# A change to a kernel

A Trainium2 kernel in Tile for eight cores. Each change is traced through the code before it is run; then its result is given, and at the end why.

## The inputs

From the reference program:

~~~python
kernel_name = 'mk_xattn_ffn_d2_seqx_r4_84fd2f'
~~~

The reference program's inputs, by name, type and shape, before any split over the cores:

~~~text
x: bfloat16 [8, 256, 256]
ctx_1024: bfloat16 [8, 256, 256]
L0_xattn_ifgate_w: bfloat16 [16, 768]
L0_xattn_ifgate_b: bfloat16 [16]
L0_xattn_outnorm_w: bfloat16 [256]
L0_ffn_w1: bfloat16 [1024, 256]
L0_ffn_b1: bfloat16 [1024]
L0_ffn_w2: bfloat16 [256, 1024]
L0_ffn_b2: bfloat16 [256]
L1_ffn_Wg: bfloat16 [256, 8]
L1_ffn_bg: bfloat16 [8]
L1_ffn_W1: bfloat16 [8, 256, 1024]
L1_ffn_b1: bfloat16 [8, 1024]
L1_ffn_W2: bfloat16 [8, 1024, 256]
L1_ffn_b2: bfloat16 [8, 256]
~~~

## The kernel

This version passes the check below. Parts that the changes do not touch are left out, as marked.

~~~python
import numpy as np
from contextlib import ExitStack
from concourse import bass, mybir
from concourse.masks import make_identity
F32 = mybir.dt.float32
BF = mybir.dt.bfloat16
H16 = mybir.dt.float16
ACT = mybir.ActivationFunctionType
OP = mybir.AluOpType
AX = mybir.AxisListType
MESH = ("core_a", "core_b", "hbm")
NEG = -30000.0
MAGIC = 1536.0
LOGF = float(np.log(np.float32(1.0 - 10 * 1e-8)))
SC = float(1.0 / np.sqrt(32.0))
LNEXP = "natural_log_exp_and_others"
def input_shard_spec():
    return {"x": (MESH, None, None), "ctx_1024": (MESH, None, None)}
def kernel(tc, ins, outs):
    nc = tc.nc
    V, S, T, G, Y = nc.vector, nc.scalar, nc.tensor, nc.gpsimd, nc.sync
    out = outs[0]
    with ExitStack() as es:
        cst = es.enter_context(tc.tile_pool(name="cst", bufs=1))
        wrk = es.enter_context(tc.tile_pool(name="wrk", bufs=1))
        rot = es.enter_context(tc.tile_pool(name="rot", bufs=2))
        psm = es.enter_context(tc.tile_pool(name="psm", bufs=5, space=bass.MemoryType.PSUM))
        psp = es.enter_context(tc.tile_pool(name="psp", bufs=2, space=bass.MemoryType.PSUM))
        psw = es.enter_context(tc.tile_pool(name="psw", bufs=1, space=bass.MemoryType.PSUM))
        pwarm = psw.tile([128, 512], F32, name="pwarm")
        def warm(n, w=512):
            for _ in range(n):
                T.matmul(pwarm[:, 0:w], lhsT=onesB[:], rhs=onesB[:, 0:1].to_broadcast([128, w]), start=True, stop=True)
        def bank(dt=F32, pool=None):
            n = 512 if dt == F32 else 1024
            return (pool or psm).tile([128, n], dt, tag="b", name="bk")
        def pbank(dt=F32):
            return bank(dt, psp)
        def after(inst):
            return tc.issue_after(getattr(inst, "ins", inst))
        acl = S.preload_act_table_set(LNEXP)
        x_in = cst.tile([128, 2, 256], BF, name="x_in")
        cx = cst.tile([128, 2, 258], BF, name="cx")
        ifw = cst.tile([128, 768], BF, name="ifw")
        V.memset(ifw[:].bitcast(F32), 0.0)
        ifb = cst.tile([1, 16], BF, name="ifb")
        w1n = cst.tile([128, 8, 256], BF, name="w1n")
        rows = cst.tile([1, 2, 256], BF, name="rows")
        w2n = cst.tile([128, 2, 1024], BF, name="w2n")
        b1r = cst.tile([128, 1024], BF, name="b1r")
        wg = cst.tile([128, 2, 8], BF, name="wg")
        bg = cst.tile([1, 8], BF, name="bg")
        mb1 = cst.tile([128, 8, 8], BF, name="mb1")
        mb2 = cst.tile([128, 256], BF, name="mb2")
        W1 = cst.tile([128, 8, 2, 1024], BF, name="W1")
        W2 = cst.tile([128, 8, 8, 256], BF, name="W2")
        Y.dma_start(out=x_in[:], in_=ins["x"][0].rearrange("(n p) d -> p n d", p=128))
        Y.dma_start(out=ifw[0:16, :], in_=ins["L0_xattn_ifgate_w"][:, :])
        Y.dma_start(out=cx[:, :, 0:256], in_=ins["ctx_1024"][0].rearrange("(n p) d -> p n d", p=128))
        Y.dma_start(out=ifb[:], in_=ins["L0_xattn_ifgate_b"].rearrange("(o f) -> o f", o=1))
        Y.dma_start(out=w1n[:], in_=ins["L0_ffn_w1"].rearrange("(n p) d -> p n d", p=128))
        Y.dma_start(out=rows[:, 0, :], in_=ins["L0_xattn_outnorm_w"].rearrange("(o f) -> o f", o=1))
        Y.dma_start(out=rows[:, 1, :], in_=ins["L0_ffn_b2"].rearrange("(o f) -> o f", o=1))
        Y.dma_start(out=w2n[:], in_=ins["L0_ffn_w2"].rearrange("(n p) d -> p n d", p=128))
        Y.dma_start(out=wg[:], in_=ins["L1_ffn_Wg"].rearrange("(n p) e -> p n e", p=128))
        Y.dma_start(out=bg[:], in_=ins["L1_ffn_bg"].rearrange("(o e) -> o e", o=1))
        with nc.allow_non_contiguous_dma(reason="small bias"):
            Y.dma_start(out=mb1[:], in_=ins["L1_ffn_b1"].rearrange("e (p j) -> p e j", j=8))
        ms = ExitStack()
        ms.enter_context(tc.manual_schedule(engines={mybir.EngineType.PE, mybir.EngineType.Activation, mybir.EngineType.DVE, mybir.EngineType.Pool}))
        onesf = cst.tile([128, 128], F32, name="onesf")
        V.memset(onesf[:], 1.0)
        onesb = cst.tile([1, 128], BF, name="onesb")
        V.memset(onesb[:], 1.0)
        idf = cst.tile([128, 128], F32, name="idf")
        G.affine_select(out=idf[:], in_=onesf[:], pattern=[[-1, 128]], base=0, channel_multiplier=1,
                        compare_op=OP.is_equal, fill=0.0)
        idb = cst.tile([128, 128], BF, name="idb")
        V.tensor_copy(idb[:], idf[:])
        utri = cst.tile([128, 128], H16, name="utri")
        G.affine_select(out=utri[:], in_=onesf[:], pattern=[[1, 128]], base=0, channel_multiplier=-1,
                        compare_op=OP.is_ge, fill=0.0)
        def cbias(v, name):
            t = cst.tile([128, 1], F32, name=name)
            V.memset(t[:], v)
            return t
# ... lines 87 to 90 left out
        KS = float(np.sqrt(32e-6))
        ebd = cbias(5e-5 / SC * KS, "ebd")
        ebm = cbias(float(-np.log(SC)), "ebm")
        idh = cst.tile([128, 128], H16, name="idh")
        V.tensor_copy(idh[:], idf[:])
        onesh = cst.tile([128, 128], H16, name="onesh")
        V.tensor_copy(onesh[:], onesf[:])
        onesB = cst.tile([128, 128], BF, name="onesB")
        V.tensor_copy(onesB[:], onesf[:])
        sel = cst.tile([128, 8], H16, name="sel")
        V.tensor_tensor(out=sel[:], in0=idh[:, 0:8], in1=idh[:, 64:72], op=OP.add)
        gspT = wrk.tile([128, 256], H16, name="gspT")
        G.memset(gspT[:].bitcast(F32), 0.0)
        G.memset(gspT[32:64, :], -1.0)
        R = cst.tile([128, 8, 256], H16, name="R")
        def rsel(q):
            S.copy(R[:, q * 2:q * 2 + 2, :], sel[:, q * 2:q * 2 + 2].unsqueeze(2).to_broadcast([128, 2, 256]))
        rsel(0)
        rsel(1)
        Gt = wrk.tile([128, 256], H16, name="Gt")
        G.memset(Gt[:].bitcast(F32), 0.0)
        kZ = cst.tile([128, 8, 256], BF, name="kZ")
        G.memset(kZ[:].rearrange("p a b -> p (a b)").bitcast(F32), 0.0)
        mk = cst.tile([128, 256], H16, name="mk")
        G.memset(mk[:].bitcast(F32), 0.0)
        G.affine_select(out=mk[:], in_=mk[:], pattern=[[1, 256]], base=0, channel_multiplier=-1,
                        compare_op=OP.is_ge, fill=NEG)
        nbig = cst.tile([8, 256], F32, name="nbig")
        G.memset(nbig[:], -3e38)
        va = cst.tile([128, 2, 8, 33], BF, name="va")
        G.memset(va[:, :, :, 32:33], 1.0)
        G.tensor_copy(va[:, :, :, 0:32], cx[:, :, 0:256].rearrange("p n (h d) -> p n h d", h=8))
        cT = cst.tile([128, 2, 256], BF, name="cT")
        cTf = cT[:].rearrange("p a b -> p (a b)")
        def kz(p, eng):
            eng.tensor_copy(kZ[p * 32:p * 32 + 32].rearrange("q (c h) s -> q c h s", c=2)[:, :, p, :], cT[p * 32:p * 32 + 32])
        iar = wrk.tile([128, 256], BF, name="iar")
        G.memset(iar[:].bitcast(F32), 0.0)
        G.memset(b1r[:].bitcast(F32), 0.0)
        G.memset(mb2[:].bitcast(F32), 0.0)
        G.memset(cx[:, :, 256:258], 1.0)
        gwb = wrk.tile([128, 2, 128], BF, name="gwb")
        G.memset(gwb[:].rearrange("p a b -> p (a b)").bitcast(F32), 0.0)
        dti = cst.tile([128, 256], F32, name="dti")
        G.iota(dti[:], pattern=[[1, 256]], base=0, channel_multiplier=-1, allow_small_or_imprecise_dtypes=True)
        for e in range(4):
            Y.dma_start(out=W1[:, e], in_=ins["L1_ffn_W1"][e].rearrange("(n p) f -> p n f", p=128))
            Y.dma_start(out=W2[:, e], in_=ins["L1_ffn_W2"][e].rearrange("(p j) d -> p j d", j=8))
        Y.dma_start(out=b1r[0:1, :], in_=ins["L0_ffn_b1"].rearrange("(o f) -> o f", o=1))
        Y.dma_start(out=b1r[64:65, :], in_=ins["L0_ffn_b1"].rearrange("(o f) -> o f", o=1))
        Y.dma_start(out=mb2[0:8, :], in_=ins["L1_ffn_b2"][:, :])
        for e in range(4, 8):
            Y.dma_start(out=W1[:, e], in_=ins["L1_ffn_W1"][e].rearrange("(n p) f -> p n f", p=128))
            Y.dma_start(out=W2[:, e], in_=ins["L1_ffn_W2"][e].rearrange("(p j) d -> p j d", j=8))
        def small(nm, n=1, dt=F32):
            return wrk.tile([128, n], dt, name=nm)
        class N:
            pass
        ter = cst.tile([128, 2, 2048], BF, name="ter")
        def ternary(wn, nm_, slot, idx, dsts):
# ... lines 151 to 153 left out
            o.be = cst.tile([128, 1], F32, name=nm_ + "be")
            o.ib = cst.tile([128, 1], F32, name=nm_ + "ib")
            cs = cst.tile([128, 1], F32, name=nm_ + "cs")
            def absv(eng=V):
                U16 = mybir.dt.uint16
                eng.tensor_scalar(out=o.ter.bitcast(U16), in0=fl.bitcast(U16), scalar1=0x7FFF, scalar2=None, op0=OP.bitwise_and)
            def colsum():
                o.pt = pbank()
                for q in range(16):
                    T.matmul(o.pt[:, 0:1], lhsT=o.ter[:, q * 128:(q + 1) * 128], rhs=onesB[:, 0:1], start=(q == 0), stop=(q == 15))
            def csum(eng):
                (S.copy if eng is S else V.tensor_copy)(cs[:], o.pt[:, 0:1])
            def total():
                T.matmul(o.pt[:, 1:2], lhsT=onesf[:], rhs=cs[:], start=True, stop=True)
            def beta():
                V.tensor_scalar(out=o.be[:], in0=o.pt[:, 1:2], scalar1=1.0 / 262144.0, scalar2=1e-5, op0=OP.mult, op1=OP.max)
                V.reciprocal(o.ib[:], o.be[:])
            def rnd(eng):
                eng.tensor_scalar(out=o.ter, in0=fl, scalar1=o.ib[:], scalar2=192.0, op0=OP.mult, op1=OP.add)
            def clip(eng):
                eng.tensor_scalar(out=o.ter, in0=o.ter, scalar1=193.0, scalar2=191.0, op0=OP.min, op1=OP.max)
            def tr(q):
                pt = pbank(BF)
                for j in range(8):
                    T.transpose(pt[:, j * 128:(j + 1) * 128], o.ter[:, idx(q, j)], idb[:])
                return pt
            def ev(q, h, pt, eng):
                d, src = dsts(q * 2 + h), pt[:, h * 512:(h + 1) * 512]
                if eng is S:
                    S.activation(out=d, in_=src, func=ACT.Copy, bias=-192.0)
                else:
                    V.tensor_scalar(out=d, in0=src, scalar1=-192.0, scalar2=None, op0=OP.add)
            o.csum, o.absv, o.colsum, o.total, o.beta, o.rnd, o.clip, o.tr, o.ev = csum, absv, colsum, total, beta, rnd, clip, tr, ev
            return o
        w1T = cst.tile([128, 2, 1024], BF, name="w1T")
        w2T = cst.tile([128, 8, 256], BF, name="w2T")
        gain = cst.tile([128, 256], F32, name="gain")
        b2b = cst.tile([128, 256], F32, name="b2b")
        def frows():
            pb = pbank()
            T.matmul(pb[:, :], lhsT=onesb[:], rhs=rows[:].rearrange("o a b -> o (a b)"), start=True, stop=True)
            S.activation(out=gain[:], in_=pb[:, 0:256], func=ACT.Identity, bias=one1[:])
            S.copy(b2b[:], pb[:, 256:512])
        def i1(k, f):
            return slice(f * 256 + k * 128, f * 256 + k * 128 + 128)
        def i2(q, j):
            ft, dh = q * 4 + j // 2, j % 2
            return slice(dh * 1024 + ft * 128, dh * 1024 + ft * 128 + 128)
        t1 = ternary(w1n, "w1", 0, i1, lambda q: w1T[:, q // 2, (q % 2) * 512:(q % 2) * 512 + 512])
        t2 = ternary(w2n, "w2", 1, i2, lambda q: w2T[:, q * 2:(q + 1) * 2, :].rearrange("p a b -> p (a b)"))
        kf = cst.tile([128, 2, 256], BF, name="kf")
        dec = cst.tile([128, 256], F32, name="dec")
        pk = cst.tile([128, 512], F32, name="pk")
        mvA = wrk.tile([128, 2, 2], F32, name="mvA")
        stA = wrk.tile([128, 2, 6], F32, name="stA")
        xn = wrk.tile([128, 2, 256], BF, name="xnA")
        for t in range(2):
            V.bn_stats(out=stA[:, t, :], in_=x_in[:, t, :])
        for t in range(2):
            V.bn_aggr(out=mvA[:, t, :], in_=stA[:, t, :])
        rsA = small("rsA", 2)
        S.activation(out=rsA[:], in_=mvA[:, :, 1], func=ACT.Ln, bias=e5[:], scale=1.0)
        S.activation(out=rsA[:], in_=rsA[:], func=ACT.Exp, scale=-0.5)
        warm(2)
        pw = pbank(BF)
        for k in range(6):
            T.transpose(pw[:, k * 128:(k + 1) * 128], ifw[:, k * 128:(k + 1) * 128], idb[:])
        ifT = cst.tile([128, 6, 16], BF, name="ifT")
        S.copy(ifT[:], pw[:, 0:768].rearrange("p (k g) -> p k g", k=6)[:, :, 0:16])
        pc = bank(BF)
        for c in range(2):
            for s in range(2):
                T.transpose(pc[:, c * 256 + s * 128: c * 256 + s * 128 + 128], cx[:, s, c * 128:(c + 1) * 128], idb[:])
        for t in range(2):
            V.tensor_scalar(out=xn[:, t, :], in0=x_in[:, t, :], scalar1=mvA[:, t, 0:1], scalar2=rsA[:, t:t + 1], op0=OP.subtract, op1=OP.mult)
        S.copy(cTf, pc[:, 0:512])
        rsel(2)
        rsel(3)
        kz(1, G)
        kz(3, G)
        warm(2, 256)
        pq = bank(BF)
        for t in range(2):
            for c in range(2):
                T.transpose(pq[:, c * 256 + t * 128:c * 256 + t * 128 + 128], xn[:, t, c * 128:(c + 1) * 128], idb[:])
        qT = wrk.tile([128, 2, 256], BF, name="qT")
        V.tensor_copy(qT[:].rearrange("p a b -> p (a b)"), pq[:, 0:512])
        kz(0, V)
        kz(2, V)
        G.tensor_scalar(out=pk[:], in0=cTf, scalar1=0.0, scalar2=None, op0=OP.max)
        warm(2, 256)
        pg = pbank()
        for t in range(2):
            sl = slice(t * 128, (t + 1) * 128)
            o = pg[:, t * 16:t * 16 + 16]
            T.matmul(o, lhsT=onesb[:], rhs=ifb[:], start=True, stop=False)
            for i, (k, c) in enumerate([(2, 0), (4, 0), (3, 1), (5, 1)]):
                T.matmul(o, lhsT=cT[:, c, sl], rhs=ifT[:, k, :], start=False, stop=False)
            for c in range(2):
                T.matmul(o, lhsT=qT[:, c, sl], rhs=ifT[:, c, :], start=False, stop=(c == 1))
        r = wrk.tile([128, 2, 16], F32, name="r")
        S.activation(out=r[:].rearrange("p a b -> p (a b)"), in_=pg[:, 0:32], func=ACT.Exp, scale=2.0 / 15.0)
        groups = [([0, 1], 0), ([2, 3], 0), ([4, 5], 0), ([6, 7], 0), ([0, 1, 2, 3], 1), ([4, 5, 6, 7], 1)]
        scs = [wrk.tile([128, 512], BF, name=f"sc{gi}") for gi in range(6)]
        pscs = {}
        def score(gi):
            heads, s = groups[gi]
            w = 256 if s == 0 else 128
            psc = bank()
            psv = psc[:].rearrange("p (h w) -> p h w", w=w)
            for i, h in enumerate(heads):
                T.matmul(psv[:, i, :], lhsT=kZ[:, h, s * 128:(s + 1) * 128], rhs=qT[:, h // 4, 256 - w:256], start=True, stop=True)
            pscs[gi] = psc
        def sc_ev(gi, eng):
            (S.copy if eng is S else V.tensor_copy)(scs[gi][:], pscs[gi][:])
        V.tensor_scalar(out=r[:], in0=r[:], scalar1=1.0, scalar2=None, op0=OP.add)
        V.reciprocal(r[:], r[:])
        warm(1, 256)
        score(0)
        score(1)
        warm(2, 256)
        sc_ev(0, S)
        ef = wrk.tile([128, 2, 8], F32, name="ef")
        S.activation(out=ef[:], in_=r[:, :, 8:16], func=ACT.Exp, scale=30.0, bias=mg15[:])
        L = wrk.tile([128, 2, 8], F32, name="L")
        S.activation(out=L[:], in_=ef[:], func=ACT.Ln, bias=one1[:], scale=1.0)
        ig = wrk.tile([128, 2, 8], F32, name="ig")
        V.tensor_scalar(out=ig[:], in0=r[:, :, 0:8], scalar1=-30.0, scalar2=15.0, op0=OP.mult, op1=OP.add)
        t1.absv()
        score(2)
        Lh = wrk.tile([128, 2, 2, 8], H16, name="Lh")
        V.tensor_copy(Lh[:, 0], L[:])
        V.tensor_tensor(out=Lh[:, 1], in0=L[:], in1=Lh[:, 0], op=OP.subtract)
        sc_ev(1, S)
        t1.colsum()
        warm(2, 256)
        pcs = pbank()
        for i in range(2):
            T.matmul(pcs[:, 0:8], lhsT=utri[:], rhs=Lh[:, i, 0, :], start=(i == 0), stop=(i == 1))
        for i in range(2):
            T.matmul(pcs[:, 8:16], lhsT=onesh[:], rhs=Lh[:, i, 0, :], start=(i == 0), stop=False)
        for i in range(2):
            T.matmul(pcs[:, 8:16], lhsT=utri[:], rhs=Lh[:, i, 1, :], start=False, stop=(i == 1))
        score(3)
        sc_ev(2, S)
        gs = wrk.tile([128, 2, 8], F32, name="gs")
        V.tensor_tensor(out=gs[:].rearrange("p a b -> p (a b)"), in0=ig[:].rearrange("p a b -> p (a b)"), in1=pcs[:, 0:16], op=OP.add)
        csb = wrk.tile([128, 2, 8], F32, name="csb")
        S.copy(csb[:].rearrange("p a b -> p (a b)"), pcs[:, 0:16])
        t2.absv()
        pgt = pbank()
        for t in range(2):
            T.transpose(pgt[0:8, t * 128:(t + 1) * 128], gs[:, t, :], idf[:])
        pgu = bank()
        for t in range(2):
            T.transpose(pgu[0:8, t * 128:(t + 1) * 128], gs[:, t, :], idf[:])
        score(4)
        S.copy(gspT[0:8, :], pgu[0:8, 0:256])
        V.tensor_tensor_scan(out=Gt[0:8, :], data0=pgt[0:8, 0:256], data1=nbig[:], initial=-3e38, op0=OP.max, op1=OP.max)
        sc_ev(3, S)
        sc_ev(4, S)
        V.tensor_tensor(out=gspT[64:72, :], in0=pgu[0:8, 0:256], in1=gspT[0:8, :], op=OP.subtract)
        score(5)
        t1.csum(S)
        sc_ev(5, S)
        def gd(h):
            V.tensor_scalar(out=R[32:40, h, :], in0=Gt[0:8, :], scalar1=idf[0:8, h:h + 1], scalar2=None, op0=OP.mult)
        for h in range(4):
            gd(h)
        sTs = []
        pas = {}
        def arg_mask(gi):
            heads, s = groups[gi]
            w = 256 if s == 0 else 128
            nh = len(heads)
            pa = bank()
            T.matmul(pa[:].rearrange("p (h w) -> p h w", w=w), lhsT=idh[:], rhs=mk[:, 0:w].unsqueeze(1).to_broadcast([128, nh, w]), start=True, stop=False)
            pas[gi] = pa
        def arg(gi):
            heads, s = groups[gi]
            w = 256 if s == 0 else 128
            T.matmul(pas[gi][:].rearrange("p (h w) -> p h w", w=w), lhsT=gspT[:, s * 128:(s + 1) * 128],
                     rhs=R[:, heads[0]:heads[-1] + 1, 256 - w:256], start=False, stop=True)
        for gi in range(4):
            arg_mask(gi)
        arg(0)
        t1.total()
        for gi, (heads, s) in enumerate(groups):
            w = 256 if s == 0 else 128
            if gi < 2:
                gd(gi * 2 + 4)
                gd(gi * 2 + 5)
            if gi == 0:
                t1.beta()
                t1.rnd(G)
            if gi == 3:
                t2.beta()
                t2.rnd(G)
            D = rot.tile([128, 512], BF, tag="D", name="D", bufs=3)
            S.activation(out=D[:], in_=pas[gi][:], func=ACT.Exp)
            if gi < 5:
                arg(gi + 1)
            if gi < 2:
                arg_mask(gi + 4)
            sT = wrk.tile([128, len(heads), w], BF, name=f"sT{gi}")
            V.tensor_tensor(out=sT[:].rearrange("p a b -> p (a b)"), in0=scs[gi][:], in1=D[:], op=OP.mult)
            sTs.append(sT)
            if gi == 0:
                t2.colsum()
                t2.csum(S)
            if gi == 1:
                t2.total()
        frows()
        pgn = pbank(H16)
        for t in range(2):
            T.transpose(pgn[:, t * 128:(t + 1) * 128], Gt[:, t * 128:(t + 1) * 128], idh[:])
        nm = wrk.tile([128, 2, 8], F32, name="nm")
        V.tensor_tensor(out=nm[:], in0=csb[:], in1=pgn[:, 0:256].rearrange("p (a b) -> p a b", a=2)[:, :, 0:8], op=OP.subtract)
        em = wrk.tile([128, 2, 8], F32, name="em")
        S.activation(out=em[:], in_=nm[:], func=ACT.Exp, bias=ebm[:], scale=1.0)
        t1.clip(V)
        t2.clip(V)
        x1 = wrk.tile([128, 2, 256], F32, name="x1")
        pvs = []
        for t in range(2):
            po = bank()
            pv = po[:, 0:264].rearrange("p (h d) -> p h d", d=33)
            for h in range(8):
                T.matmul(pv[:, h, :], lhsT=sTs[h // 2][:, h % 2, t * 128:(t + 1) * 128], rhs=va[:, 0, h, :], start=True, stop=(t == 0))
                if t == 1:
                    T.matmul(pv[:, h, :], lhsT=sTs[4 + h // 4][:, h % 4, :], rhs=va[:, 1, h, :], start=False, stop=True)
            pvs.append(pv)
        sq = wrk.tile([128, 2, 8, 32], F32, name="sqA")
        og = wrk.tile([128, 2, 8, 32], F32, name="ogA")
        d = wrk.tile([128, 2, 8], F32, name="dA")
        ss = wrk.tile([128, 2, 8], F32, name="ssA")
        wt = [t1.tr(0), t1.tr(1)]
        for t in range(2):
            pv = pvs[t]
            S.activation(out=sq[:, t], in_=pv[:, :, 0:32], func=ACT.Square)
            V.scalar_tensor_tensor(out=d[:, t], in0=pv[:, :, 32], scalar=-1.0, in1=em[:, t, :], op0=OP.mult, op1=OP.max)
        for t in range(2):
            V.tensor_tensor(out=d[:, t], in0=d[:, t], in1=pvs[t][:, :, 32], op=OP.max)
        S.activation(out=d[:], in_=d[:], func=ACT.Square, scale=KS, bias=ebd[:])
        t1.ev(0, 0, wt[0], S)
        for t in range(2):
            V.tensor_reduce(out=ss[:, t], in_=sq[:, t], axis=AX.X, op=OP.add)
        V.tensor_tensor(out=ss[:], in0=ss[:], in1=d[:], op=OP.add)
        S.activation(out=ss[:], in_=ss[:], func=ACT.Ln, scale=1.0 / 32.0)
        S.activation(out=ss[:], in_=ss[:], func=ACT.Exp, scale=-0.5)
        t1.ev(0, 1, wt[0], S)
        t1.ev(1, 0, wt[1], S)
        t1.ev(1, 1, wt[1], S)
        wt = [t2.tr(0), t2.tr(1)]
        warm(4)
        t2.ev(0, 0, wt[0], S)
        for t in range(2):
            V.tensor_tensor(out=og[:, t], in0=pvs[t][:, :, 0:32], in1=gain[:].rearrange("p (h d) -> p h d", d=32), op=OP.mult)
        for t in range(2):
            V.tensor_tensor(out=og[:, t], in0=og[:, t], in1=ss[:, t].unsqueeze(2).to_broadcast([128, 8, 32]), op=OP.mult)
            V.tensor_tensor(out=x1[:, t, :], in0=og[:, t].rearrange("p h d -> p (h d)"), in1=x_in[:, t, :], op=OP.add)
        def stats2(x, nm):
            st = wrk.tile([128, 2, 6], F32, name=nm + "st")
            mv = wrk.tile([128, 2, 2], F32, name=nm + "mv")
            for t in range(2):
                V.bn_stats(out=st[:, t, :], in_=x[:, t, :])
            for t in range(2):
                V.bn_aggr(out=mv[:, t, :], in_=st[:, t, :])
            return mv
        x1b = wrk.tile([128, 2, 256], F32, name="x1b")
        xc = wrk.tile([128, 2, 256], F32, name="xc")
        MB, cB, kB, ab, iab, icB, lnB = (wrk.tile([128, 2], F32, name=n) for n in ("MB", "cB", "kB", "abB", "iab", "icB", "lnB"))
        q1 = wrk.tile([128, 2, 256], H16, name="q1")
        q1T = wrk.tile([128, 2, 2, 128], BF, name="q1T")
        for t in range(2):
            G.tensor_tensor(out=x1b[:, t, :], in0=x1[:, t, :], in1=b2b[:], op=OP.add)
        mv = stats2(x1, "B")
        S.activation(out=lnB[:], in_=mv[:, :, 1], func=ACT.Ln, scale=1.0 + 1e-5, bias=e10[:])
        S.activation(out=icB[:], in_=lnB[:], func=ACT.Exp, scale=0.5)
        S.activation(out=cB[:], in_=lnB[:], func=ACT.Exp, scale=-0.5)
        S.activation(out=pk[:], in_=pk[:], func=ACT.Ln, bias=one1[:], scale=1.0)
        t2.ev(0, 1, wt[0], S)
        t2.ev(1, 0, wt[1], S)
        t2.ev(1, 1, wt[1], S)
        S.preload_act_table_set("gelu_and_others")
        warm(4)
        for t in range(2):
            V.tensor_scalar(out=xc[:, t, :], in0=x1[:, t, :], scalar1=mv[:, t, 0:1], scalar2=None, op0=OP.subtract)
        for t in range(2):
            V.tensor_reduce(out=MB[:, t:t + 1], in_=xc[:, t, :], axis=AX.X, op=OP.max, apply_absolute_value=True)
        V.tensor_scalar(out=MB[:], in0=MB[:], scalar1=1e-10, scalar2=1.0 / 127.0, op0=OP.max, op1=OP.mult)
        V.reciprocal(kB[:], MB[:])
        for t in range(2):
            V.tensor_scalar(out=q1[:, t, :], in0=xc[:, t, :], scalar1=kB[:, t:t + 1], scalar2=MAGIC, op0=OP.mult, op1=OP.add)
        V.scalar_tensor_tensor(out=iab[:], in0=kB[:], scalar=t1.ib[:], in1=icB[:], op0=OP.mult, op1=OP.mult)
        V.scalar_tensor_tensor(out=ab[:], in0=MB[:], scalar=t1.be[:], in1=cB[:], op0=OP.mult, op1=OP.mult)
        p1 = bank(H16)
        for t in range(2):
            for k in range(2):
                T.transpose(p1[:, t * 256 + k * 128:t * 256 + (k + 1) * 128], q1[:, t, k * 128:(k + 1) * 128], idh[:])
        pr = pbank()
        for t in range(2):
            T.transpose(pr[0:1, t * 128:(t + 1) * 128], iab[:, t:t + 1], idf[:])
        for t in range(2):
            V.tensor_scalar(out=q1T[:, t].rearrange("p a b -> p (a b)"), in0=p1[:, t * 256:(t + 1) * 256], scalar1=-MAGIC, scalar2=None, op0=OP.add)
        S.copy(iar[0:1, :], pr[0:1, 0:256])
        V.tensor_tensor(out=iar[64:65, :], in0=pr[0:1, 0:256], in1=iar[0:1, :], op=OP.subtract)
        V.scalar_tensor_tensor(out=pk[:], in0=cTf, scalar=0.0, in1=pk[:], op0=OP.min, op1=OP.add)
        hh = wrk.tile([128, 2, 1024], F32, name="hh")
        am = wrk.tile([128, 2, 2], F32, name="am")
        sqa = wrk.tile([128, 2, 2], F32, name="sqa")
        phs = []
        for t in range(2):
            for n in range(2):
                ph = bank()
                for k in range(2):
                    T.matmul(ph[:], lhsT=q1T[:, t, k, :], rhs=w1T[:, k, n * 512:(n + 1) * 512], start=(k == 0), stop=False)
                phs.append(ph)
            for n in range(2):
                T.matmul(phs[t * 2 + n][:], lhsT=iar[:, t * 128:(t + 1) * 128], rhs=b1r[:, n * 512:(n + 1) * 512], start=False, stop=True)
        warm(6)
        M2, s2, c2, k2_, ab2 = (wrk.tile([128, 2], F32, name=n) for n in ("M2", "s2", "c2", "k2", "ab2"))
        q2 = wrk.tile([128, 2, 1024], H16, name="q2")
        x2 = wrk.tile([128, 2, 256], F32, name="x2")
        q2T = wrk.tile([128, 2, 8, 128], BF, name="q2T")
        jkb = wrk.tile([128, 1024], BF, name="jkb")
        C2 = float(1e-5 * np.sqrt(1e-5))
        def amax(t, n):
            V.tensor_reduce(out=am[:, t, n:n + 1], in_=hh[:, t, n * 512:(n + 1) * 512], axis=AX.X, op=OP.max, apply_absolute_value=True)
        def mx(t, i):
            c1 = slice(t, t + 1)
            if i == 0:
                V.tensor_tensor(out=M2[:, c1], in0=am[:, t, 0:1], in1=am[:, t, 1:2], op=OP.max)
            elif i == 1:
                V.tensor_scalar(out=M2[:, c1], in0=M2[:, c1], scalar1=C2, scalar2=1.0 / 127.0, op0=OP.max, op1=OP.mult)
            else:
                V.reciprocal(k2_[:, c1], M2[:, c1])
        def quant(t):
            V.tensor_scalar(out=q2[:, t], in0=hh[:, t], scalar1=k2_[:, t:t + 1], scalar2=MAGIC, op0=OP.mult, op1=OP.add)
            p2 = bank(H16)
            for j in range(8):
                T.transpose(p2[:, j * 128:(j + 1) * 128], q2[:, t, j * 128:(j + 1) * 128], idh[:])
            return p2
        def qev(t, h, p2):
            V.tensor_scalar(out=q2T[:, t, h * 4:h * 4 + 4].rearrange("p a b -> p (a b)"), in0=p2[:, h * 512:(h + 1) * 512], scalar1=-MAGIC, scalar2=None, op0=OP.add)
        for t in range(2):
            for n in range(2):
                S.activation(out=hh[:, t, n * 512:(n + 1) * 512], in_=phs[t * 2 + n][:], func=ACT.Gelu, scale=ab[:, t:t + 1])
        for t in range(2):
            S.activation(out=jkb[:], in_=hh[:, t, :], func=ACT.Square, accum_out=s2[:, t:t + 1])
        S.preload_act_table_set(LNEXP)
        S.activation(out=c2[:], in_=s2[:], func=ACT.Ln, scale=1.0 / 1024.0, bias=e5[:])
        S.activation(out=c2[:], in_=c2[:], func=ACT.Exp, scale=-0.5)
        amax(0, 0)
        amax(0, 1)
# ... lines 509 to 516 left out
        mx(1, 2)
        warm(2)
        p2b = quant(1)
        qev(0, 0, p2a)
        qev(0, 1, p2a)
        qev(1, 0, p2b)
        S.activation(out=q2T[:, 1, 4:8].rearrange("p a b -> p (a b)"), in_=p2b[:, 512:1024], func=ACT.Copy, bias=-MAGIC)
        V.scalar_tensor_tensor(out=ab2[:], in0=M2[:], scalar=t2.be[:], in1=c2[:], op0=OP.mult, op1=OP.mult)
        pys = []
        for t in range(2):
            py = bank()
            for j in range(8):
                T.matmul(py[:, 0:256], lhsT=q2T[:, t, j, :], rhs=w2T[:, j, :], start=(j == 0), stop=(j == 7))
# ... lines 530 to 534 left out
        S.activation(out=dec[:], in_=dti[:], func=ACT.Exp, scale=LOGF)
        G.affine_select(out=dec[:], in_=dec[:], pattern=[[1, 256]], base=0, channel_multiplier=-1,
                        compare_op=OP.is_ge, fill=0.0)
        S.activation(out=kf[:].rearrange("p a b -> p (a b)"), in_=pk[:], func=ACT.Exp, scale=5.0)
        qf = wrk.tile([128, 2, 2, 128], BF, name="qf")
        rs_ = small("rsC", 2)
        x3 = wrk.tile([128, 2, 256], F32, name="x3")
        mv = stats2(x2, "C")
        S.activation(out=rs_[:], in_=mv[:, :, 1], func=ACT.Ln, bias=e5[:], scale=1.0)
        S.activation(out=rs_[:], in_=rs_[:], func=ACT.Exp, scale=-0.5)
        pp = wrk.tile([128, 2, 256], F32, name="pp")
        mm = wrk.tile([128, 2, 256], F32, name="mm")
        qn = wrk.tile([128, 2, 256], BF, name="qn")
# ... lines 548 to 565 left out
        for t in range(2):
# ... lines 567 to 570 left out
            C0 = wrk.tile([128, 256], BF, name=f"C0{t}")
# ... lines 572 to 589 left out
        xT = wrk.tile([128, 2, 256], BF, name="xT")
        xTl = wrk.tile([128, 2, 256], BF, name="xTl")
        rsD = small("rsD", 2)
        xh = wrk.tile([128, 2, 256], BF, name="xh")
        xl = wrk.tile([128, 2, 256], BF, name="xl")
        xf = wrk.tile([128, 2, 256], F32, name="xf")
        mv = stats2(x3, "D")
        S.activation(out=rsD[:], in_=mv[:, :, 1], func=ACT.Ln, bias=e5[:], scale=1.0)
        S.activation(out=rsD[:], in_=rsD[:], func=ACT.Exp, scale=-0.5)
# ... lines 599 to 606 left out
        mb1f = cst.tile([128, 8, 8], F32, name="mb1f")
        V.tensor_copy(mb1f[:], mb1[:])
        acc = wrk.tile([128, 2, 256], F32, name="acc")
        gw = wrk.tile([128, 2, 8], F32, name="gw")
        lg = wrk.tile([128, 2, 8], F32, name="lg")
        m8 = wrk.tile([128, 2, 8], F32, name="m8")
        df, th, wl = small("df", 2), small("thg", 2), small("wl", 2)
        ga = wrk.tile([128, 2, 8], F32, name="ga")
        gwT = wrk.tile([128, 256], BF, name="gwT")
        def gate1():
            for t in range(2):
                V.tensor_scalar(out=xf[:, t], in0=x3[:, t, :], scalar1=mv[:, t, 0:1], scalar2=rsD[:, t:t + 1], op0=OP.subtract, op1=OP.mult)
                V.tensor_tensor(out=xl[:, t, :], in0=xf[:, t], in1=xh[:, t, :], op=OP.subtract)
            pql = pbank(BF)
            for t in range(2):
                for k in range(2):
                    T.transpose(pql[:, k * 256 + t * 128:k * 256 + t * 128 + 128], xl[:, t, k * 128:(k + 1) * 128], idb[:])
            V.tensor_copy(xTl[:].rearrange("p a b -> p (a b)"), pql[:, 0:512])
# ... lines 625 to 637 left out
        def gate3():
            S.activation(out=th[:], in_=df[:], func=ACT.Tanh, scale=0.5)
            V.tensor_scalar(out=wl[:], in0=th[:], scalar1=-0.5, scalar2=0.5, op0=OP.mult, op1=OP.add)
            for t in range(2):
                V.tensor_scalar(out=ga[:, t, :], in0=lg[:, t, :], scalar1=m8[:, t, 0:1], scalar2=th[:, t:t + 1], op0=OP.is_ge, op1=OP.mult)
                V.tensor_scalar(out=gw[:, t, :], in0=lg[:, t, :], scalar1=m8[:, t, 1:2], scalar2=wl[:, t:t + 1], op0=OP.is_ge, op1=OP.mult)
            V.tensor_tensor(out=gw[:], in0=gw[:], in1=ga[:], op=OP.add)
            V.tensor_copy(gwb[:, :, 0:8], gw[:])
        def gate4():
            pgw = pbank(BF)
            for t in range(2):
                T.transpose(pgw[:, t * 128:(t + 1) * 128], gwb[:, t, :], idb[:])
            V.tensor_copy(gwT[:], pgw[:, 0:256])
            pbb = pbank()
            for t in range(2):
                T.matmul(pbb[:, t * 256:(t + 1) * 256], lhsT=gwT[:, t * 128:(t + 1) * 128], rhs=mb2[:], start=True, stop=True)
            V.tensor_tensor(out=acc[:].rearrange("p a b -> p (a b)"), in0=pbb[:], in1=x3[:].rearrange("p a b -> p (a b)"), op=OP.add)
        hTs = {}
        def up(e):
            hT = rot.tile([128, 8, 256], BF, tag="hT", name="hT", bufs=2)
# ... lines 658 to 668 left out
        obs = [wrk.tile([128, 256], BF, name=f"ob{t}") for t in range(2)]
        def down(e, ts=(0, 1)):
            hT = hTs[e]
            for t in ts:
                py = pbank()
                for j in range(8):
                    T.matmul(py[:, 0:256], lhsT=hT[:, j, t * 128:(t + 1) * 128], rhs=W2[:, e, j, :], start=(j == 0), stop=(j == 7))
                V.scalar_tensor_tensor(out=obs[t][:] if e == 7 else acc[:, t, :], in0=py[:, 0:256], scalar=gw[:, t, e:e + 1],
                                       in1=acc[:, t, :], op0=OP.mult, op1=OP.add)
# ... lines 678 to 703 left out
~~~

## The check

Each version is built for the chip and then run in the instruction-level simulator with its race detector on. The run must end, and the outputs must be finite and agree with the reference within bounds. A version can fail by a data race, a semaphore race, a deadlock, NaN or inf, wrong values, a read of memory that it has not written, or a refusal by the build. The simulator fills memory that was never written with NaN and refuses most reads of bytes that still belong to an earlier tile. Tile gives a tile its slot at its first write; tiles of one tag take their slots in the order in which the code first writes them, while other ready work may be reordered; a deadlock over slots is found when the kernel is built.

## Change 1, to the kernel above

~~~diff
--- before.py
+++ after.py
@@ -41,8 +41,7 @@
         acl = S.preload_act_table_set(LNEXP)
         x_in = cst.tile([128, 2, 256], BF, name="x_in")
         cx = cst.tile([128, 2, 258], BF, name="cx")
-        ifw = cst.tile([128, 768], BF, name="ifw")
-        V.memset(ifw[:].bitcast(F32), 0.0)
+        ifw = cst.tile([16, 768], BF, name="ifw")
         ifb = cst.tile([1, 16], BF, name="ifb")
         w1n = cst.tile([128, 8, 256], BF, name="w1n")
         rows = cst.tile([1, 2, 256], BF, name="rows")
@@ -55,7 +54,7 @@
         W1 = cst.tile([128, 8, 2, 1024], BF, name="W1")
         W2 = cst.tile([128, 8, 8, 256], BF, name="W2")
         Y.dma_start(out=x_in[:], in_=ins["x"][0].rearrange("(n p) d -> p n d", p=128))
-        Y.dma_start(out=ifw[0:16, :], in_=ins["L0_xattn_ifgate_w"][:, :])
+        Y.dma_start(out=ifw[:], in_=ins["L0_xattn_ifgate_w"][:, :])
         Y.dma_start(out=cx[:, :, 0:256], in_=ins["ctx_1024"][0].rearrange("(n p) d -> p n d", p=128))
         Y.dma_start(out=ifb[:], in_=ins["L0_xattn_ifgate_b"].rearrange("(o f) -> o f", o=1))
         Y.dma_start(out=w1n[:], in_=ins["L0_ffn_w1"].rearrange("(n p) d -> p n d", p=128))
@@ -100,12 +99,15 @@
         sel = cst.tile([128, 8], H16, name="sel")
         V.tensor_tensor(out=sel[:], in0=idh[:, 0:8], in1=idh[:, 64:72], op=OP.add)
         gspT = wrk.tile([128, 256], H16, name="gspT")
-        G.memset(gspT[:].bitcast(F32), 0.0)
-        G.memset(gspT[32:64, :], -1.0)
+        gsp = wrk.tile([128, 2, 128], H16, name="gsp")
+        G.memset(gsp[:].rearrange("p a b -> p (a b)").bitcast(F32), 0.0)
+        G.memset(gsp[:, :, 32:40], -1.0)
+        nones = cst.tile([128, 128], BF, name="nones")
+        G.memset(nones[:], -1.0)
         R = cst.tile([128, 8, 256], H16, name="R")
-        def rsel(q):
-            S.copy(R[:, q * 2:q * 2 + 2, :], sel[:, q * 2:q * 2 + 2].unsqueeze(2).to_broadcast([128, 2, 256]))
-        rsel(0)
+        def rsel(q, eng=S):
+            (S.copy if eng is S else V.tensor_copy)(R[:, q * 2:q * 2 + 2, :], sel[:, q * 2:q * 2 + 2].unsqueeze(2).to_broadcast([128, 2, 256]))
+        rsel(0, V)
         rsel(1)
         Gt = wrk.tile([128, 256], H16, name="Gt")
         G.memset(Gt[:].bitcast(F32), 0.0)
@@ -119,20 +121,16 @@
         G.memset(nbig[:], -3e38)
         va = cst.tile([128, 2, 8, 33], BF, name="va")
         G.memset(va[:, :, :, 32:33], 1.0)
-        G.tensor_copy(va[:, :, :, 0:32], cx[:, :, 0:256].rearrange("p n (h d) -> p n h d", h=8))
         cT = cst.tile([128, 2, 256], BF, name="cT")
         cTf = cT[:].rearrange("p a b -> p (a b)")
         def kz(p, eng):
             eng.tensor_copy(kZ[p * 32:p * 32 + 32].rearrange("q (c h) s -> q c h s", c=2)[:, :, p, :], cT[p * 32:p * 32 + 32])
         iar = wrk.tile([128, 256], BF, name="iar")
-        G.memset(iar[:].bitcast(F32), 0.0)
         G.memset(b1r[:].bitcast(F32), 0.0)
         G.memset(mb2[:].bitcast(F32), 0.0)
         G.memset(cx[:, :, 256:258], 1.0)
         gwb = wrk.tile([128, 2, 128], BF, name="gwb")
-        G.memset(gwb[:].rearrange("p a b -> p (a b)").bitcast(F32), 0.0)
         dti = cst.tile([128, 256], F32, name="dti")
-        G.iota(dti[:], pattern=[[1, 256]], base=0, channel_multiplier=-1, allow_small_or_imprecise_dtypes=True)
         for e in range(4):
             Y.dma_start(out=W1[:, e], in_=ins["L1_ffn_W1"][e].rearrange("(n p) f -> p n f", p=128))
             Y.dma_start(out=W2[:, e], in_=ins["L1_ffn_W2"][e].rearrange("(p j) d -> p j d", j=8))
@@ -212,47 +210,62 @@
         for t in range(2):
             V.bn_aggr(out=mvA[:, t, :], in_=stA[:, t, :])
         rsA = small("rsA", 2)
+        warm(2)
+        px = bank(BF)
+        for t in range(2):
+            for c in range(2):
+                T.transpose(px[:, c * 256 + t * 128:c * 256 + t * 128 + 128], x_in[:, t, c * 128:(c + 1) * 128], idb[:])
+        xrT = wrk.tile([128, 2, 256], BF, name="xrT")
+        S.copy(xrT[:].rearrange("p a b -> p (a b)"), px[:, 0:512])
         S.activation(out=rsA[:], in_=mvA[:, :, 1], func=ACT.Ln, bias=e5[:], scale=1.0)
         S.activation(out=rsA[:], in_=rsA[:], func=ACT.Exp, scale=-0.5)
-        warm(2)
         pw = pbank(BF)
         for k in range(6):
-            T.transpose(pw[:, k * 128:(k + 1) * 128], ifw[:, k * 128:(k + 1) * 128], idb[:])
+            T.transpose(pw[:, k * 16:(k + 1) * 16], ifw[:, k * 128:(k + 1) * 128], idb[0:16, 0:16])
         ifT = cst.tile([128, 6, 16], BF, name="ifT")
-        S.copy(ifT[:], pw[:, 0:768].rearrange("p (k g) -> p k g", k=6)[:, :, 0:16])
+        V.tensor_copy(ifT[:].rearrange("p k g -> p (k g)"), pw[:, 0:96])
         pc = bank(BF)
         for c in range(2):
             for s in range(2):
                 T.transpose(pc[:, c * 256 + s * 128: c * 256 + s * 128 + 128], cx[:, s, c * 128:(c + 1) * 128], idb[:])
+        V.tensor_copy(cTf, pc[:, 0:512])
+        rsel(2)
+        pg = pbank()
+        for c in range(2):
+            T.matmul(pg[:, 64:80], lhsT=nones[:], rhs=ifT[:, c, :], start=(c == 0), stop=(c == 1))
+        for t in range(2):
+            for c in range(2):
+                T.matmul(pg[:, t * 16:t * 16 + 16], lhsT=xrT[:, c, t * 128:(t + 1) * 128], rhs=ifT[:, c, :], start=(c == 0), stop=(c == 1))
+        warm(1, 256)
+        for t in range(2):
+            sl = slice(t * 128, (t + 1) * 128)
+            o = pg[:, 32 + t * 16:48 + t * 16]
+            T.matmul(o, lhsT=onesb[:], rhs=ifb[:], start=True, stop=False)
+            for i, (k, c) in enumerate([(2, 0), (4, 0), (3, 1), (5, 1)]):
+                T.matmul(o, lhsT=cT[:, c, sl], rhs=ifT[:, k, :], start=False, stop=(i == 3))
+        sw = wrk.tile([128, 16], F32, name="sw")
+        V.tensor_copy(sw[:], pg[:, 64:80])
         for t in range(2):
             V.tensor_scalar(out=xn[:, t, :], in0=x_in[:, t, :], scalar1=mvA[:, t, 0:1], scalar2=rsA[:, t:t + 1], op0=OP.subtract, op1=OP.mult)
-        S.copy(cTf, pc[:, 0:512])
-        rsel(2)
-        rsel(3)
+        r = wrk.tile([128, 2, 16], F32, name="r")
+        for t in range(2):
+            V.scalar_tensor_tensor(out=r[:, t], in0=sw[:], scalar=mvA[:, t, 0:1], in1=pg[:, t * 16:t * 16 + 16], op0=OP.mult, op1=OP.add)
+        for t in range(2):
+            V.scalar_tensor_tensor(out=r[:, t], in0=r[:, t], scalar=rsA[:, t:t + 1], in1=pg[:, 32 + t * 16:48 + t * 16], op0=OP.mult, op1=OP.add)
+        S.activation(out=r[:], in_=r[:], func=ACT.Exp, scale=2.0 / 15.0)
         kz(1, G)
         kz(3, G)
-        warm(2, 256)
+        G.tensor_copy(va[:, :, :, 0:32], cx[:, :, 0:256].rearrange("p n (h d) -> p n h d", h=8))
+        G.tensor_scalar(out=pk[:], in0=cTf, scalar1=0.0, scalar2=None, op0=OP.max)
+        G.memset(iar[:].bitcast(F32), 0.0)
+        G.memset(gwb[:].rearrange("p a b -> p (a b)").bitcast(F32), 0.0)
+        G.iota(dti[:], pattern=[[1, 256]], base=0, channel_multiplier=-1, allow_small_or_imprecise_dtypes=True)
         pq = bank(BF)
         for t in range(2):
             for c in range(2):
                 T.transpose(pq[:, c * 256 + t * 128:c * 256 + t * 128 + 128], xn[:, t, c * 128:(c + 1) * 128], idb[:])
         qT = wrk.tile([128, 2, 256], BF, name="qT")
-        V.tensor_copy(qT[:].rearrange("p a b -> p (a b)"), pq[:, 0:512])
-        kz(0, V)
-        kz(2, V)
-        G.tensor_scalar(out=pk[:], in0=cTf, scalar1=0.0, scalar2=None, op0=OP.max)
-        warm(2, 256)
-        pg = pbank()
-        for t in range(2):
-            sl = slice(t * 128, (t + 1) * 128)
-            o = pg[:, t * 16:t * 16 + 16]
-            T.matmul(o, lhsT=onesb[:], rhs=ifb[:], start=True, stop=False)
-            for i, (k, c) in enumerate([(2, 0), (4, 0), (3, 1), (5, 1)]):
-                T.matmul(o, lhsT=cT[:, c, sl], rhs=ifT[:, k, :], start=False, stop=False)
-            for c in range(2):
-                T.matmul(o, lhsT=qT[:, c, sl], rhs=ifT[:, c, :], start=False, stop=(c == 1))
-        r = wrk.tile([128, 2, 16], F32, name="r")
-        S.activation(out=r[:].rearrange("p a b -> p (a b)"), in_=pg[:, 0:32], func=ACT.Exp, scale=2.0 / 15.0)
+        warm(1, 256)
         groups = [([0, 1], 0), ([2, 3], 0), ([4, 5], 0), ([6, 7], 0), ([0, 1, 2, 3], 1), ([4, 5, 6, 7], 1)]
         scs = [wrk.tile([128, 512], BF, name=f"sc{gi}") for gi in range(6)]
         pscs = {}
@@ -268,25 +281,21 @@
             (S.copy if eng is S else V.tensor_copy)(scs[gi][:], pscs[gi][:])
         V.tensor_scalar(out=r[:], in0=r[:], scalar1=1.0, scalar2=None, op0=OP.add)
         V.reciprocal(r[:], r[:])
-        warm(1, 256)
+        V.tensor_copy(qT[:].rearrange("p a b -> p (a b)"), pq[:, 0:512])
+        kz(0, V)
         score(0)
-        score(1)
-        warm(2, 256)
-        sc_ev(0, S)
         ef = wrk.tile([128, 2, 8], F32, name="ef")
         S.activation(out=ef[:], in_=r[:, :, 8:16], func=ACT.Exp, scale=30.0, bias=mg15[:])
         L = wrk.tile([128, 2, 8], F32, name="L")
         S.activation(out=L[:], in_=ef[:], func=ACT.Ln, bias=one1[:], scale=1.0)
         ig = wrk.tile([128, 2, 8], F32, name="ig")
         V.tensor_scalar(out=ig[:], in0=r[:, :, 0:8], scalar1=-30.0, scalar2=15.0, op0=OP.mult, op1=OP.add)
-        t1.absv()
-        score(2)
         Lh = wrk.tile([128, 2, 2, 8], H16, name="Lh")
         V.tensor_copy(Lh[:, 0], L[:])
         V.tensor_tensor(out=Lh[:, 1], in0=L[:], in1=Lh[:, 0], op=OP.subtract)
-        sc_ev(1, S)
-        t1.colsum()
-        warm(2, 256)
+        sc_ev(0, S)
+        kz(2, V)
+        t1.absv()
         pcs = pbank()
         for i in range(2):
             T.matmul(pcs[:, 0:8], lhsT=utri[:], rhs=Lh[:, i, 0, :], start=(i == 0), stop=(i == 1))
@@ -294,28 +303,30 @@
             T.matmul(pcs[:, 8:16], lhsT=onesh[:], rhs=Lh[:, i, 0, :], start=(i == 0), stop=False)
         for i in range(2):
             T.matmul(pcs[:, 8:16], lhsT=utri[:], rhs=Lh[:, i, 1, :], start=False, stop=(i == 1))
-        score(3)
-        sc_ev(2, S)
+        score(1)
         gs = wrk.tile([128, 2, 8], F32, name="gs")
         V.tensor_tensor(out=gs[:].rearrange("p a b -> p (a b)"), in0=ig[:].rearrange("p a b -> p (a b)"), in1=pcs[:, 0:16], op=OP.add)
+        V.tensor_copy(gsp[:, :, 0:8], gs[:])
+        V.tensor_tensor(out=gsp[:, :, 64:72], in0=gs[:], in1=gsp[:, :, 0:8], op=OP.subtract)
         csb = wrk.tile([128, 2, 8], F32, name="csb")
         S.copy(csb[:].rearrange("p a b -> p (a b)"), pcs[:, 0:16])
-        t2.absv()
+        sc_ev(1, S)
+        score(2)
         pgt = pbank()
         for t in range(2):
             T.transpose(pgt[0:8, t * 128:(t + 1) * 128], gs[:, t, :], idf[:])
-        pgu = bank()
-        for t in range(2):
-            T.transpose(pgu[0:8, t * 128:(t + 1) * 128], gs[:, t, :], idf[:])
+        pgu = bank(H16)
+        for t in range(2):
+            T.transpose(pgu[:, t * 128:(t + 1) * 128], gsp[:, t, :], idh[:])
+        S.copy(gspT[:], pgu[:, 0:256])
+        V.tensor_tensor_scan(out=Gt[0:8, :], data0=pgt[0:8, 0:256], data1=nbig[:], initial=-3e38, op0=OP.max, op1=OP.max)
+        t1.colsum()
+        score(3)
         score(4)
-        S.copy(gspT[0:8, :], pgu[0:8, 0:256])
-        V.tensor_tensor_scan(out=Gt[0:8, :], data0=pgt[0:8, 0:256], data1=nbig[:], initial=-3e38, op0=OP.max, op1=OP.max)
+        score(5)
+        sc_ev(2, S)
         sc_ev(3, S)
-        sc_ev(4, S)
-        V.tensor_tensor(out=gspT[64:72, :], in0=pgu[0:8, 0:256], in1=gspT[0:8, :], op=OP.subtract)
-        score(5)
         t1.csum(S)
-        sc_ev(5, S)
         def gd(h):
             V.tensor_scalar(out=R[32:40, h, :], in0=Gt[0:8, :], scalar1=idf[0:8, h:h + 1], scalar2=None, op0=OP.mult)
         for h in range(4):
@@ -334,35 +345,39 @@
             w = 256 if s == 0 else 128
             T.matmul(pas[gi][:].rearrange("p (h w) -> p h w", w=w), lhsT=gspT[:, s * 128:(s + 1) * 128],
                      rhs=R[:, heads[0]:heads[-1] + 1, 256 - w:256], start=False, stop=True)
-        for gi in range(4):
+        for gi in range(3):
             arg_mask(gi)
+        t1.total()
         arg(0)
-        t1.total()
         for gi, (heads, s) in enumerate(groups):
             w = 256 if s == 0 else 128
-            if gi < 2:
-                gd(gi * 2 + 4)
-                gd(gi * 2 + 5)
-            if gi == 0:
-                t1.beta()
-                t1.rnd(G)
-            if gi == 3:
-                t2.beta()
-                t2.rnd(G)
             D = rot.tile([128, 512], BF, tag="D", name="D", bufs=3)
             S.activation(out=D[:], in_=pas[gi][:], func=ACT.Exp)
             if gi < 5:
                 arg(gi + 1)
+            if gi < 3:
+                arg_mask(gi + 3)
+            if gi == 0:
+                sc_ev(4, S)
+                t1.beta()
+                t1.rnd(G)
+            if gi == 1:
+                sc_ev(5, S)
             if gi < 2:
-                arg_mask(gi + 4)
+                gd(gi * 2 + 4)
+                gd(gi * 2 + 5)
             sT = wrk.tile([128, len(heads), w], BF, name=f"sT{gi}")
             V.tensor_tensor(out=sT[:].rearrange("p a b -> p (a b)"), in0=scs[gi][:], in1=D[:], op=OP.mult)
             sTs.append(sT)
             if gi == 0:
+                t2.absv()
                 t2.colsum()
+            if gi == 2:
                 t2.csum(S)
-            if gi == 1:
                 t2.total()
+            if gi == 3:
+                t2.beta()
+                t2.rnd(G)
         frows()
         pgn = pbank(H16)
         for t in range(2):
@@ -372,7 +387,6 @@
         em = wrk.tile([128, 2, 8], F32, name="em")
         S.activation(out=em[:], in_=nm[:], func=ACT.Exp, bias=ebm[:], scale=1.0)
         t1.clip(V)
-        t2.clip(V)
         x1 = wrk.tile([128, 2, 256], F32, name="x1")
         pvs = []
         for t in range(2):
@@ -395,23 +409,21 @@
         for t in range(2):
             V.tensor_tensor(out=d[:, t], in0=d[:, t], in1=pvs[t][:, :, 32], op=OP.max)
         S.activation(out=d[:], in_=d[:], func=ACT.Square, scale=KS, bias=ebd[:])
-        t1.ev(0, 0, wt[0], S)
         for t in range(2):
             V.tensor_reduce(out=ss[:, t], in_=sq[:, t], axis=AX.X, op=OP.add)
         V.tensor_tensor(out=ss[:], in0=ss[:], in1=d[:], op=OP.add)
         S.activation(out=ss[:], in_=ss[:], func=ACT.Ln, scale=1.0 / 32.0)
         S.activation(out=ss[:], in_=ss[:], func=ACT.Exp, scale=-0.5)
+        t1.ev(0, 0, wt[0], S)
         t1.ev(0, 1, wt[0], S)
         t1.ev(1, 0, wt[1], S)
         t1.ev(1, 1, wt[1], S)
-        wt = [t2.tr(0), t2.tr(1)]
-        warm(4)
-        t2.ev(0, 0, wt[0], S)
         for t in range(2):
             V.tensor_tensor(out=og[:, t], in0=pvs[t][:, :, 0:32], in1=gain[:].rearrange("p (h d) -> p h d", d=32), op=OP.mult)
         for t in range(2):
             V.tensor_tensor(out=og[:, t], in0=og[:, t], in1=ss[:, t].unsqueeze(2).to_broadcast([128, 8, 32]), op=OP.mult)
             V.tensor_tensor(out=x1[:, t, :], in0=og[:, t].rearrange("p h d -> p (h d)"), in1=x_in[:, t, :], op=OP.add)
+        warm(6)
         def stats2(x, nm):
             st = wrk.tile([128, 2, 6], F32, name=nm + "st")
             mv = wrk.tile([128, 2, 2], F32, name=nm + "mv")
@@ -432,9 +444,6 @@
         S.activation(out=icB[:], in_=lnB[:], func=ACT.Exp, scale=0.5)
         S.activation(out=cB[:], in_=lnB[:], func=ACT.Exp, scale=-0.5)
         S.activation(out=pk[:], in_=pk[:], func=ACT.Ln, bias=one1[:], scale=1.0)
-        t2.ev(0, 1, wt[0], S)
-        t2.ev(1, 0, wt[1], S)
-        t2.ev(1, 1, wt[1], S)
         S.preload_act_table_set("gelu_and_others")
         warm(4)
         for t in range(2):
@@ -458,7 +467,7 @@
             V.tensor_scalar(out=q1T[:, t].rearrange("p a b -> p (a b)"), in0=p1[:, t * 256:(t + 1) * 256], scalar1=-MAGIC, scalar2=None, op0=OP.add)
         S.copy(iar[0:1, :], pr[0:1, 0:256])
         V.tensor_tensor(out=iar[64:65, :], in0=pr[0:1, 0:256], in1=iar[0:1, :], op=OP.subtract)
-        V.scalar_tensor_tensor(out=pk[:], in0=cTf, scalar=0.0, in1=pk[:], op0=OP.min, op1=OP.add)
+        t2.clip(V)
         hh = wrk.tile([128, 2, 1024], F32, name="hh")
         am = wrk.tile([128, 2, 2], F32, name="am")
         sqa = wrk.tile([128, 2, 2], F32, name="sqa")
@@ -471,7 +480,8 @@
                 phs.append(ph)
             for n in range(2):
                 T.matmul(phs[t * 2 + n][:], lhsT=iar[:, t * 128:(t + 1) * 128], rhs=b1r[:, n * 512:(n + 1) * 512], start=False, stop=True)
-        warm(6)
+        wt = [t2.tr(0), t2.tr(1)]
+        warm(2)
         M2, s2, c2, k2_, ab2 = (wrk.tile([128, 2], F32, name=n) for n in ("M2", "s2", "c2", "k2", "ab2"))
         q2 = wrk.tile([128, 2, 1024], H16, name="q2")
         x2 = wrk.tile([128, 2, 256], F32, name="x2")
@@ -499,6 +509,9 @@
         for t in range(2):
             for n in range(2):
                 S.activation(out=hh[:, t, n * 512:(n + 1) * 512], in_=phs[t * 2 + n][:], func=ACT.Gelu, scale=ab[:, t:t + 1])
+        for q in range(2):
+            for h in range(2):
+                t2.ev(q, h, wt[q], S)
         for t in range(2):
             S.activation(out=jkb[:], in_=hh[:, t, :], func=ACT.Square, accum_out=s2[:, t:t + 1])
         S.preload_act_table_set(LNEXP)
@@ -521,6 +534,7 @@
         qev(0, 1, p2a)
         qev(1, 0, p2b)
         S.activation(out=q2T[:, 1, 4:8].rearrange("p a b -> p (a b)"), in_=p2b[:, 512:1024], func=ACT.Copy, bias=-MAGIC)
+        V.scalar_tensor_tensor(out=pk[:], in0=cTf, scalar=0.0, in1=pk[:], op0=OP.min, op1=OP.add)
         V.scalar_tensor_tensor(out=ab2[:], in0=M2[:], scalar=t2.be[:], in1=c2[:], op0=OP.mult, op1=OP.mult)
         pys = []
         for t in range(2):
~~~

### Trace

1. Hunks in order.
 - `ifw` shrinks to [16,768]; its memset goes and the DMA fills the whole tile.
 - `gspT` loses its memsets. New: `gsp` [128,2,128] H16, with 0 and -1 memsets, and `nones` [128,128] BF. `rsel` gains an engine argument.
 - Four Pool instructions (`va` copy, `iar` and `gwb` memsets, `iota`) move later.
 - New `px` bank and `xrT`. `pw` is packed into 96 columns. `cTf` is copied on V. `rsel` calls move. `pg` is split into column ranges 0:32, 32:64 and 64:80, combined through `sw`.
 - Score, `absv`, `colsum` and `sc_ev` are reordered. `pgu` becomes an H16 bank from `gsp`.
 - The group loop is reordered: three masks ahead, with `gd`, `t1` and `t2` steps moved.
 - `t2.clip`, `t2.tr`, `t2.ev`, the `pk` step and the warms move.

2. `ifw` has 16 partitions, all written by `Y.dma_start(out=ifw[:], ...)`. The transpose takes a [16,128] input and `idb[0:16, 0:16]`, and writes [128,16] at columns k*16. For k=0 that is 0:16, for k=3 it is 48:64, for k=5 it is 80:96. The reader takes `pw[:, 0:96]`, exactly these. Each run is 16 bf16 elements, even in count and starting at a multiple of 32 bytes, so the paired-slot transpose write that the Trainium skill describes (PSUM page) lands every element at its own address. The layout p, (k g) matches `ifT`.

3. Is the split gate algebra the same? `nones` is -1, so `pg[:, 64:80]` is minus the column sum of the `ifT` weights for k=0,1, repeated on all partitions. Then `r = mean*sw + x·W`, and `r = r*rs + rest`, which equals rs*(x-mean)·W + rest. Each `scalar_tensor_tensor` has one PSUM input (`in1`); `sw`, `r` and the scalars are in SBUF. The limit of one PSUM tensor input on VectorE is kept.

4. Do the groups in the `pg` bank disturb each other? Order on PE: 64:80 with c=0 start and c=1 stop; then 0:16, 16:32, then 32:48 and 48:64. Each group finishes before the next start flag. That flag clears bits and keeps data (Trainium skill, PSUM), so finished columns survive. The warm matmul between them writes `pwarm`, another bank. Nothing is lost here.

5. `gspT` without memsets: `S.copy(gspT[:], pgu[:, 0:256])` writes all 128 partitions and 256 columns. `pgu` is filled by two [128,128] transposes of `gsp`. `gsp` is zeroed in full, -1 at 32:40, hi at 0:8, lo at 64:72. After transposition rows 0:8 are hi, 32:40 are -1, 64:72 are lo and the others 0. Formerly rows 40:64 were also -1, but `sel` rows 40:64 are 0, so the product is unchanged where `R` holds `sel`.

6. Does `R` hold `sel` everywhere? `rsel(q)` writes `R[:, q*2:q*2+2, :]` over 128 partitions.
 - `rsel(0, V)`: heads 0,1.
 - `rsel(1)`: heads 2,3.
 - `rsel(2)` after the `cTf` copy: heads 4,5.
 - Heads 6,7 need `rsel(3)`. The removed lines contain both `rsel(2)` and `rsel(3)`; the added lines contain only `rsel(2)`.

 Could another line fill heads 6,7? `R` is created after the omitted lines 87 to 90, and the omitted lines 151 to 153 are the head of `ternary`, which takes weights and slots. Other printed writers of `R` are only `gd(h)`, with `R[32:40, h, :]`.

7. What reads those bytes? `gd(6)` and `gd(7)` run at gi=1 and write partitions 32:40 of heads 6,7. Partitions 0:32 and 40:128 have no write. At gi=2 the loop calls `arg(3)`: heads [6,7], w=256, `rhs=R[:, 6:8, 0:256]`, all 128 partitions. This matmul therefore reads 120 never-written partitions of two heads. `gspT` zeros do not hide it: 0 times NaN is NaN, and rows 0:8 and 64:72 are nonzero anyway. `arg(5)` reads `R[:, 4:8, 128:256]` and meets the same bytes. `R` is a bufs=1 tile under its own name in `cst`, so nothing else lends it contents. This fault does not depend on the schedule.

8. Are the earlier args safe? `arg(0)` reads heads 0,1, with `gd(0..3)` before it. `arg(1)` reads heads 2,3. `arg(2)`, issued at gi=1, reads heads 4,5, covered by `rsel(2)` and by `gd(4)`, `gd(5)` at gi=0. Thus `arg(3)` is the first bad read.

9. Could a slot deadlock come sooner, at build? `psm` has 5 slots, first writes in order: px, pc, pq, s0, s1, s2, pgu, s3, s4, s5, pa0, pa1, pa2, pa3, pa4, pa5. s2 needs px released (`S.copy` into `xrT`, earlier). s4 needs s0 (`sc_ev(0, S)`, earlier). s5 needs s1 (`sc_ev(1, S)`). pa0 needs pgu, pa1 needs s2, pa2 needs s3, all read in earlier lines. pa3 at gi=0 can use pa0's slot after `D` or s4's after `sc_ev(4, S)`. In the latter case PE waits for S, whose queue runs `D` of gi=0, needing only `arg(0)`, then `sc_ev(4, S)`. There is no cycle; pa4 and `sc_ev(5, S)` repeat the pattern.

10. `psp` has 2 slots: pw, pg, pcs, pgt, t1.pt, t2.pt, pb, pgn. pcs needs pw's V copy; pgt needs pg's V reads; t1.pt needs pcs, read by `gs` and `csb`; t2.pt needs pgt's scan; pb needs `t1.beta` at gi=0; pgn needs `t2.beta` at gi=3, before `frows()`. Afterwards t1.tr(0), t1.tr(1), pr, t2.tr(0) and t2.tr(1) wait for `frows` copies, `nm`, `t1.ev` and the `iar` reads, all issued earlier on S or V. No cycle appears.

11. Moved Pool work: `va` is copied before the value matmuls, `iar` is zeroed before `S.copy(iar[0:1, :], ...)`, `gwb` before gate3, `iota` before `dec`. `pk` max comes after the V copy of `cTf` and before its Ln; the min step still precedes the final Exp of `kf`. `t2.clip` comes before the moved `t2.tr`, and `t2.ev` before the down matmuls on `w2T`. Each reader finds its bytes written. SBUF growth is about 2 KiB, from `gsp`, `nones`, `xrT` and `sw`.

12. Weighing: the gate split, packed transposes and slot order close. The missing `rsel(3)` leaves `R[:, 6:8, :]` unwritten outside partitions 32:40, and `arg(3)` reads it on every schedule. The forecast is a read of never-written memory at that matmul. The same fault could be reported as NaN on the way, since the simulator fills such memory with NaN, but its nature is the unwritten read.

Verdict before the run: it reads memory that it has not written, or goes out of bounds (chance of passing: 3 in 100).

### Result

The version read memory that it had not written, or went out of bounds.

~~~text
concourse.bass_interp.WorkerFailure: Worker process crashed during simulation: 1 (exit code 1), 2 (exit code 1), 3 (exit code 1), 4 (exit code 1), 5 (exit code 1), 6 (exit code 1), 7 (exit code 1), 8 (exit code 1)
Worker 1 raised RuntimeError: Attempt to read data for sbuf tensor R_177 (id: 38) accessed memory that's partially uninitialized
(The other workers' errors are in this exception's `raised`, and on stderr.)
~~~

## Trying a fix

Steps 6 and 7 already found this: `rsel(3)` was dropped, so heads 6 and 7 of `R` hold only the rows 32:40 that `gd` writes. The message names the tensor `R_177` as partially uninitialized, which fits the read in `arg(3)`. The printed part gives no instruction or range.

~~~diff
--- before.py
+++ after.py
@@ -231,4 +231,5 @@
         V.tensor_copy(cTf, pc[:, 0:512])
         rsel(2)
+        rsel(3)
         pg = pbank()
         for c in range(2):
~~~

`rsel(3)` now fills heads 6 and 7 over 128 partitions before `gd(6)` and `gd(7)` overwrite rows 32:40, so `arg(3)` and `arg(5)` read only written bytes. It takes no new tile or PSUM slot, and its input `sel` is ready long before. The remaining risk is a second fault behind the first, in the split gate, the reordered group loop or left-out lines; the walk over slots and readers shows none. Chance of passing: 88 in 100.

The patched version passed the check.

The run confirms that filling heads 6 and 7 before `gd(6)` and `gd(7)` removes the refused read, and that no second fault in the split gate or the group loop fails the check; the patched version was not run on a chip. The patch cures the fault. It gives up none of the change, but puts one more copy on S ahead of the Exp of `r`; `rsel(3, V)` anywhere before `gd(6)` would serve too.

## Why change 1 failed

The deciding rule comes from the stated check: a `T.matmul` operand may be read only where every byte of it was written, and the partial writes of `gd` do not make the other partitions of a head valid. Before the change `rsel(3)` stood right after `rsel(2)` and protected both readers.

A chip would be harmed too (not run): the code needs `sel` in those heads, and leftover SBUF bytes would multiply the gate rows of `gspT`, giving wrong `D` and `sT` for heads 6 and 7.

The trace in hindsight. The forecast reached the real cause. Steps 6 and 7 decided it, by counting the `rsel` calls against the heads and then naming the reader. Recounts agree: 120 unwritten partitions, 96 packed columns of `pw`, slot orders of five and two. Step 11's "about 2 KiB" also holds: 512 bytes for `gsp`, 256 for `nones`, 1024 for `xrT` and 64 for `sw`, with nothing saved on `ifw`, whose bytes stay reserved on all partitions. The failing run settles the `R` read and, as it reached the simulator, that the version was built without a slot deadlock. The patched version's pass supports the gate split, the slot order and the moved Pool work, since the patch leaves them alone. Step 6 set aside left-out lines on grounds of position.

To carry over. When a change moves or re-engines the calls that each fill one slice of a buffer, list the slice indices after the edit and compare them with every reader's range, partitions included.
